# Self-attention phase: earlier normalisation and context statistics on the Vector engine, value projection moved to the other PSUM bank, Exp table loaded ahead of each batch

A Trainium2 kernel in raw Bass, reviewed for correctness before it was run.

## The reference

~~~python
import numpy as np
import jax
import jax.numpy as jnp
def _softmax(x, axis=-1):
    return jax.nn.softmax(x, axis=axis)
def _gelu(x):
    return jax.nn.gelu(x, approximate=True)
def _silu(x):
    return jax.nn.silu(x)
def _sigmoid(x):
    return jax.nn.sigmoid(x)
def _layernorm(x, axis=-1, eps=1e-05):
    m = jnp.mean(x, axis=axis, keepdims=True)
    v = jnp.var(x, axis=axis, keepdims=True)
    return (x - m) / jnp.sqrt(v + eps)
def _scatter_add(tgt, idx, src, axis=0):
    return tgt.at[idx].add(src)
def _segment_sum(src, seg, n):
    return jax.ops.segment_sum(src, seg, n)
kernel_name = 'mk_decoder_preln_d1_seqx_r4_a5c9f9'
def setup_inputs(seed: int=0):
    np.random.seed(seed)
    _w = jnp.asarray
    def _rec_inputs():
        import jax
        import jax.numpy as jnp
        _rk = jax.random.key(seed)
        x = 0.0002279 + 0.9999 * jax.random.normal(jax.random.fold_in(_rk, 1), (16, 256, 256), jnp.float32)
        _lenS = 256 - jax.random.randint(jax.random.fold_in(_rk, 7), (16,), 0, max(1, 256 // 4) + 1, jnp.int32)
        _lenS2 = 256 - jax.random.randint(jax.random.fold_in(_rk, 8), (16,), 0, max(1, 256 // 4) + 1, jnp.int32)
        _ctx_1024P = jax.random.normal(jax.random.fold_in(_rk, 11), (16, 16, 256), jnp.float32)
        _ctx_1024c = jax.random.dirichlet(jax.random.fold_in(_rk, 511), 0.3 * jnp.ones((16,), jnp.float32), (16, 256))
        _ctx_1024t = jnp.einsum('bsk,bkd->bsd', _ctx_1024c, _ctx_1024P)
        _ctx_1024t = _ctx_1024t * jax.lax.rsqrt(jnp.mean(jnp.square(_ctx_1024t)) + 1e-12) * 0.953939
        ctx_1024 = -7.10856e-05 + 0.999911 * (_ctx_1024t + 0.3 * jax.random.normal(jax.random.fold_in(_rk, 611), (16, 256, 256), jnp.float32))
        return (x, ctx_1024)
    x, ctx_1024 = _rec_inputs()
    def _L0_attn_setup():
        import jax, jax.numpy as jnp
        import numpy as np
        import math
        B, T, D = (2, 512, 256)
        N_HEADS = 16
        D_HEAD = D // N_HEADS
        def _rope_tables(t, d_head, dtype=jnp.float32):
            theta = 1.0 / 10000.0 ** (jnp.arange(0, d_head, 2, dtype=jnp.float32) / d_head)
            angles = jnp.outer(jnp.arange(t, dtype=jnp.float32), theta)
            angles = jnp.concatenate([angles, angles], axis=-1)
            return (jnp.cos(angles).astype(dtype), jnp.sin(angles).astype(dtype))
        def _rotate_half(x):
            half = x.shape[-1] // 2
            return jnp.concatenate([-x[..., half:], x[..., :half]], axis=-1)
        def _apply_rope(x, cos, sin):
            return x * cos[None, None] + _rotate_half(x) * sin[None, None]
        key = jax.random.key(seed)
        k1, k2, k3, k4 = jax.random.split(key, 4)
        s_in = 1.0 / math.sqrt(D)
        return {'x': jax.random.normal(k1, (B, T, D), dtype=jnp.float32), 'w_qkv': jax.random.normal(k2, (D, 3 * D), dtype=jnp.float32) * s_in, 'w_out': jax.random.normal(k3, (D, D), dtype=jnp.float32) * s_in, 'b_out': jax.random.normal(k4, (D,), dtype=jnp.float32) * 0.01}
    _L0_attn_all = _L0_attn_setup()
    _L0_attn_in = {k: v for k, v in _L0_attn_all.items() if k in ('w_qkv', 'w_out', 'b_out')}
    del _L0_attn_all
    def _L0_xattn_setup():
        import jax, jax.numpy as jnp
        import numpy as np
        EPS = 1e-05
        def layer_norm(x, w, b):
            mu = jnp.mean(x, axis=-1, keepdims=True)
            var = jnp.mean((x - mu) ** 2, axis=-1, keepdims=True)
            return (x - mu) * jax.lax.rsqrt(var + EPS) * w + b
        key = jax.random.key(seed)
        ks = jax.random.split(key, 8)
        b, Nx, Nz, D = (16, 1024, 64, 256)
        H, Dh = (8, 64)
        inner = H * Dh
        s = 1.0 / np.sqrt(D)
        return {'x': jax.random.normal(ks[0], (b, Nx, D), jnp.float32), 'latents': jax.random.normal(ks[1], (b, Nz, D), jnp.float32), 'ln_media_w': jnp.ones((D,), jnp.float32), 'ln_media_b': jnp.zeros((D,), jnp.float32), 'ln_lat_w': jnp.ones((D,), jnp.float32), 'ln_lat_b': jnp.zeros((D,), jnp.float32), 'Wq': jax.random.normal(ks[2], (D, inner), jnp.float32) * s, 'Wk': jax.random.normal(ks[3], (D, inner), jnp.float32) * s, 'Wv': jax.random.normal(ks[4], (D, inner), jnp.float32) * s, 'Wout': jax.random.normal(ks[5], (inner, D), jnp.float32) * (1.0 / np.sqrt(inner))}
    _L0_xattn_all = _L0_xattn_setup()
    _L0_xattn_in = {k: v for k, v in _L0_xattn_all.items() if k in ('ln_media_w', 'ln_media_b', 'ln_lat_w', 'ln_lat_b', 'Wq', 'Wk', 'Wv', 'Wout')}
    del _L0_xattn_all
    def _L0_ffn_setup():
        import jax, jax.numpy as jnp
        import numpy as np
        BS, L, D = (4, 512, 256)
        H, E, K = (8, 16, 2)
        HD = D // H
        I = 1024 // H
        key = jax.random.key(seed)
        ks = jax.random.split(key, 10)
        s = lambda k, shp, fan: jax.random.normal(k, shp, jnp.float32) / np.sqrt(fan)
        return {'x': jax.random.normal(ks[0], (BS, L, D), jnp.float32), 'Wm': s(ks[1], (D, D), D), 'bm': jnp.zeros((D,), jnp.float32), 'expert_emb': jax.random.normal(ks[2], (HD, E), jnp.float32), 'W1': s(ks[3], (E, HD, I), HD), 'b1': jnp.zeros((E, I), jnp.float32), 'W2': s(ks[4], (E, I, HD), I), 'b2': jnp.zeros((E, HD), jnp.float32), 'Wo': s(ks[5], (D, D), D), 'bo': jnp.zeros((D,), jnp.float32)}
    _L0_ffn_all = _L0_ffn_setup()
    _L0_ffn_in = {k: v for k, v in _L0_ffn_all.items() if k in ('Wm', 'bm', 'expert_emb', 'W1', 'b1', 'W2', 'b2', 'Wo', 'bo')}
    del _L0_ffn_all
    return {'x': x, 'ctx_1024': ctx_1024, 'L0_attn_w_qkv': _L0_attn_in['w_qkv'], 'L0_attn_w_out': _L0_attn_in['w_out'], 'L0_attn_b_out': _L0_attn_in['b_out'], 'L0_xattn_ln_media_w': _L0_xattn_in['ln_media_w'], 'L0_xattn_ln_media_b': _L0_xattn_in['ln_media_b'], 'L0_xattn_ln_lat_w': _L0_xattn_in['ln_lat_w'], 'L0_xattn_ln_lat_b': _L0_xattn_in['ln_lat_b'], 'L0_xattn_Wq': _L0_xattn_in['Wq'], 'L0_xattn_Wk': _L0_xattn_in['Wk'], 'L0_xattn_Wv': _L0_xattn_in['Wv'], 'L0_xattn_Wout': _L0_xattn_in['Wout'], 'L0_ffn_Wm': _L0_ffn_in['Wm'], 'L0_ffn_bm': _L0_ffn_in['bm'], 'L0_ffn_expert_emb': _L0_ffn_in['expert_emb'], 'L0_ffn_W1': _L0_ffn_in['W1'], 'L0_ffn_b1': _L0_ffn_in['b1'], 'L0_ffn_W2': _L0_ffn_in['W2'], 'L0_ffn_b2': _L0_ffn_in['b2'], 'L0_ffn_Wo': _L0_ffn_in['Wo'], 'L0_ffn_bo': _L0_ffn_in['bo']}
def reference(x, ctx_1024, L0_attn_w_qkv, L0_attn_w_out, L0_attn_b_out, L0_xattn_ln_media_w, L0_xattn_ln_media_b, L0_xattn_ln_lat_w, L0_xattn_ln_lat_b, L0_xattn_Wq, L0_xattn_Wk, L0_xattn_Wv, L0_xattn_Wout, L0_ffn_Wm, L0_ffn_bm, L0_ffn_expert_emb, L0_ffn_W1, L0_ffn_b1, L0_ffn_W2, L0_ffn_b2, L0_ffn_Wo, L0_ffn_bo):
    import jax
    import jax.numpy as jnp
    def _L0_attn_ref(x, w_qkv, w_out, b_out):
        import jax, jax.numpy as jnp
        import numpy as np
        import math
        B, T, D = (2, 512, 256)
        N_HEADS = 16
        D_HEAD = D // N_HEADS
        def _rope_tables(t, d_head, dtype=jnp.float32):
            theta = 1.0 / 10000.0 ** (jnp.arange(0, d_head, 2, dtype=jnp.float32) / d_head)
            angles = jnp.outer(jnp.arange(t, dtype=jnp.float32), theta)
            angles = jnp.concatenate([angles, angles], axis=-1)
            return (jnp.cos(angles).astype(dtype), jnp.sin(angles).astype(dtype))
        def _rotate_half(x):
            half = x.shape[-1] // 2
            return jnp.concatenate([-x[..., half:], x[..., :half]], axis=-1)
        def _apply_rope(x, cos, sin):
            return x * cos[None, None] + _rotate_half(x) * sin[None, None]
        b, t, d = x.shape
        qkv = x @ w_qkv
        qkv = qkv.reshape(b, t, 3, N_HEADS, D_HEAD)
        q = jnp.transpose(qkv[:, :, 0], (0, 2, 1, 3))
        k = jnp.transpose(qkv[:, :, 1], (0, 2, 1, 3))
        v = jnp.transpose(qkv[:, :, 2], (0, 2, 1, 3))
        cos, sin = _rope_tables(t, D_HEAD, x.dtype)
        q = _apply_rope(q, cos, sin)
        k = _apply_rope(k, cos, sin)
        scores = jnp.einsum('bhqd,bhkd->bhqk', q, k) / math.sqrt(D_HEAD)
        probs = jax.nn.softmax(scores, axis=-1)
        out = jnp.einsum('bhqk,bhkd->bhqd', probs, v)
        out = jnp.transpose(out, (0, 2, 1, 3)).reshape(b, t, d)
        return out @ w_out + b_out
    def _L0_xattn_ref(x, latents, ln_media_w, ln_media_b, ln_lat_w, ln_lat_b, Wq, Wk, Wv, Wout):
        import jax, jax.numpy as jnp
        import numpy as np
        EPS = 1e-05
        def layer_norm(x, w, b):
            mu = jnp.mean(x, axis=-1, keepdims=True)
            var = jnp.mean((x - mu) ** 2, axis=-1, keepdims=True)
            return (x - mu) * jax.lax.rsqrt(var + EPS) * w + b
        H, Dh = (8, 64)
        scale = Dh ** (-0.5)
        b, Nz, D = latents.shape
        xn = layer_norm(x, ln_media_w, ln_media_b)
        zn = layer_norm(latents, ln_lat_w, ln_lat_b)
        q = (zn @ Wq).reshape(b, Nz, H, Dh).transpose(0, 2, 1, 3)
        kv_in = jnp.concatenate([xn, zn], axis=1)
        F = kv_in.shape[1]
        k = (kv_in @ Wk).reshape(b, F, H, Dh).transpose(0, 2, 1, 3)
        v = (kv_in @ Wv).reshape(b, F, H, Dh).transpose(0, 2, 1, 3)
        sim = jnp.einsum('bhqd,bhfd->bhqf', q * scale, k)
        alphas = jax.nn.softmax(sim, axis=-1)
        out = jnp.einsum('bhqf,bhfd->bhqd', alphas, v)
        out = out.transpose(0, 2, 1, 3).reshape(b, Nz, H * Dh)
        return out @ Wout
    def _L0_ffn_ref(x, Wm, bm, expert_emb, W1, b1, W2, b2, Wo, bo):
        import jax, jax.numpy as jnp
        import numpy as np
        BS, L, D = (4, 512, 256)
        H, E, K = (8, 16, 2)
        HD = D // H
        I = 1024 // H
        bs, L_, d = x.shape
        h = x @ Wm + bm
        t = h.reshape(bs * L_ * H, HD)
        logits = t @ expert_emb
        w = jax.nn.softmax(logits, axis=-1)
        topw, topi = jax.lax.top_k(w, K)
        hmid = jax.nn.gelu(jnp.einsum('td,edi->tei', t, W1) + b1, approximate=False)
        eo = jnp.einsum('tei,eio->teo', hmid, W2) + b2
        sel = jnp.take_along_axis(eo, topi[:, :, None], axis=1)
        comb = (sel * topw[:, :, None]).sum(axis=1)
        out = comb.reshape(bs, L_, d)
        return out @ Wo + bo
    x = x + _L0_attn_ref(_layernorm(x, axis=-1), L0_attn_w_qkv, L0_attn_w_out, L0_attn_b_out)
    x = x + _L0_xattn_ref(ctx_1024, _layernorm(x, axis=-1), L0_xattn_ln_media_w, L0_xattn_ln_media_b, L0_xattn_ln_lat_w, L0_xattn_ln_lat_b, L0_xattn_Wq, L0_xattn_Wk, L0_xattn_Wv, L0_xattn_Wout)
    x = x + _L0_ffn_ref(_layernorm(x, axis=-1), L0_ffn_Wm, L0_ffn_bm, L0_ffn_expert_emb, L0_ffn_W1, L0_ffn_b1, L0_ffn_W2, L0_ffn_b2, L0_ffn_Wo, L0_ffn_bo)
    return x
_drawn_inputs = setup_inputs
def setup_inputs(seed=0):
    import zlib
    import numpy as np
    out = dict(_drawn_inputs(seed))
    spreads = {'L0_xattn_ln_media_w': (1.0, 0.2),
     'L0_xattn_ln_media_b': (0.0, 0.1),
     'L0_xattn_ln_lat_w': (1.0, 0.2),
     'L0_xattn_ln_lat_b': (0.0, 0.1),
     'L0_ffn_bm': (0.0, 0.1),
     'L0_ffn_b1': (0.0, 0.1),
     'L0_ffn_b2': (0.0, 0.1),
     'L0_ffn_bo': (0.0, 0.1)}
    factors = {'L0_attn_b_out': 3.251}
    for name, (base, spread) in spreads.items():
        noise = np.random.default_rng([zlib.crc32(name.encode()), seed]).standard_normal(out[name].shape)
        drawn = base * np.exp(spread * noise) if base else spread * noise
        out[name] = jnp.asarray(drawn.astype(out[name].dtype))
    for name, factor in factors.items():
        out[name] = (out[name] * factor).astype(out[name].dtype)
    return out
~~~

## The kernel before

This version passed the check below.

Parts that the change does not touch are left out, as marked.

~~~python
from contextlib import ExitStack
import numpy as np
import concourse.bass as bass
from concourse import mybir
F32 = mybir.dt.float32
F16 = mybir.dt.float16
ALU = mybir.AluOpType
ACT = mybir.ActivationFunctionType
AX = mybir.AxisListType.X
P = 128
B, S, D = 16, 256, 256
TILES = B * S // P
QT = S // P
EPS = 1e-5
H1, DH1 = 16, 16
H2, DH2 = 8, 64
INNER = H2 * DH2
KV = 2 * S
HF, HD, E, I = 8, 32, 16, 128
CH = 512
CHUNKS = B * S // CH
CT_ = CH // P
# ... lines 23 to 27 left out
class Env:
# ... lines 29 to 35 left out
    def sb(self, name, shape, dt=F32):
        return self.ctx.enter_context(self.nc.sbuf_tensor(f"{self.name}_{name}", shape, dt))
    def psum(self, name, banks=1):
        shape = [P, 512] if banks == 1 else [P, banks, 512]
        return self.ctx.enter_context(self.nc.psum_tensor(f"{self.name}_ps_{name}", shape, F32))
    def sem(self, name, credit=0):
        return Count(self.ctx.enter_context(self.nc.semaphore(f"{self.name}_{name}")), credit)
# ... lines 43 to 63 left out
Q_SCALE = K_SCALE = 16.0
S_SCALE = DH1 ** -0.5 / (Q_SCALE * K_SCALE)
def self_attention(nc, X, C, ident, x_raw, c_raw, qk_parts, x_in, context, ident_in, w_qkv, w_out, b_out, rope):
    PAIRS = H1 // 2
    HP = PAIRS // 2
    with Env(nc, "p1") as env:
# ... lines 70 to 78 left out
        xn = env.sb("xn", [P, QT, D])
        xnT = env.sb("xnT", [P, 2, S])
        rt = env.sb("rt", [P, 2, 2 * S])
        qkf = env.sb("qkf", [P, 2, S])
        parts = env.sb("parts", [P, 2, 2, S], F16)
        qs = env.sb("qs", [96, PAIRS, S], F16)
        ks = env.sb("ks", [96, PAIRS, 2, S], F16)
        v = env.sb("v", [P, QT, H1, 2 * DH1])
        prob = env.sb("prob", [P, 2, QT, 2, S])
        smax = env.sb("smax", [P, 2, QT, 2])
        nmax = env.sb("nmax", [P, 2, QT, 2])
        pT = env.sb("pT", [P, 8, 2, S])
        oT = env.sb("oT", [P, 4, S])
        rinv = env.sb("rinv", [P, 2 * QT * 4])
        on = env.sb("on", [P, QT, D])
        onT = env.sb("onT", [P, 2, S])
        res = env.sb("res", [P, QT, D])
        ps_s = [env.psum(f"s{i}") for i in range(2)]
        ps_t = [env.psum(f"t{i}") for i in range(2)]
        ps_o = env.psum("o")
        ps_p = [env.psum(f"p{i}") for i in range(2)]
        ps_m = env.psum("m")
        x_loaded, w_loaded, filled = env.sem("x_loaded"), env.sem("w_loaded"), env.sem("filled")
        stats, std_ready, step = env.sem("stats"), env.sem("std_ready"), env.sem("step")
        wrot_ready, c_loaded = env.sem("wrot_ready"), env.sem("c_loaded")
        xn_ready = env.sem("xn_ready")
        xnT_ps = env.sem("xnT_ps")
        xnT_ready = env.sem("xnT_ready")
        qk_ps = env.sem("qk_ps")
        qk_mul = env.sem("qk_mul", 2)
        qk_sum = env.sem("qk_sum", 2)
        hi_ready = env.sem("hi_ready")
# ... lines 111 to 114 left out
        v_ps = env.sem("v_ps", 1)
        v_ready = env.sem("v_ready", 1)
        s_ps = env.sem("s_ps", 16)
        smax_ready = env.sem("smax_ready")
        nmax_ready = env.sem("nmax_ready")
        exp_done = env.sem("exp_done", 4)
        pT_ps = env.sem("pT_ps", 4)
        pT_act = env.sem("pT_act", 1)
        pT_dve = env.sem("pT_dve", 1)
        o_ps = env.sem("o_ps", 2)
        oT_ready = env.sem("oT_ready", 1)
        o_tok = env.sem("o_tok", 2)
        rinv_ready = env.sem("rinv_ready")
        on_ready = env.sem("on_ready", 3)
        onT_ps = env.sem("onT_ps", 1)
        onT_ready = env.sem("onT_ready")
        out_ps = env.sem("out_ps", 2)
        res_ready = env.sem("res_ready", 1)
        x_done = env.sem("x_done")
        block = env.block()
        W_ALL = 16 * 6
        ROPE_STEP = (1, 2, 5, 6)
        @block.sync
        def _(sp):
            sp.sem_inc(stored.sem, stored.credit)
            xv = x_in.rearrange("b (t p) d -> p (b t) d", p=P)
            for n in range(4):
                sp.dma_start(X[:, 8 * n:8 * n + 8, :], xv[:, 8 * n:8 * n + 8, :]).then_inc(x_loaded.sem, 16)
            sp.dma_start(wqkv[:], w_qkv.rearrange("(k p) n -> p k n", p=P)).then_inc(w_loaded.sem, 16)
            sp.dma_start(cs[:], rope).then_inc(w_loaded.sem, 16)
            sp.dma_start(ident[:], ident_in).then_inc(w_loaded.sem, 16)
            sp.dma_start(wout[:], w_out.rearrange("(k p) n -> p k n", p=P)).then_inc(w_loaded.sem, 16)
            for t in range(QT):
                sp.dma_start(bout[:, t, :], b_out.rearrange("(a n) -> a n", a=1).broadcast_to([P, D])
                             ).then_inc(w_loaded.sem, 16)
            cv = context.rearrange("b (t p) d -> p (b t) d", p=P)
            for n in range(4):
                sp.dma_start(C[:, 8 * n:8 * n + 8, :], cv[:, 8 * n:8 * n + 8, :]).then_inc(c_loaded.sem, 16)
            sp.wait_ge(filled.sem, 2)
            def stack(b, n):
                half = n // 2
                pairs = slice(HP * half, HP * half + HP)
                sp.wait_ge(lo_ready.sem, lo_ready.at(4 * b + n + 1))
                sp.dma_start(qk_parts[n], parts[:, n % 2, :, :]).then_inc(stored.sem, 16)
                sp.wait_ge(stored.sem, stored.at(16 * (4 * b + n + 1)))
                sp.wait_ge(s_ps.sem, s_ps.at(16 * (b - 1) + 8 * half + 8))
                for r in range(3):
                    if n % 2 == 0:
                        src = qk_parts[n, :, (0, 0, 1)[r], :].rearrange("(u a) s -> a u s", u=HP)
                        sp.dma_start(qs[32 * r:32 * r + 32, pairs, :], src).then_inc(q_stacked.sem, 16)
                    else:
# ... lines 166 to 168 left out
                            sp.dma_start(ks[row:row + DH1, pairs, hh, :], src[hh]).then_inc(k_stacked.sem, 16)
                if n % 2 == 0:
                    sp.wait_ge(q_stacked.sem, q_stacked.at(48 * (2 * b + half + 1)))
                else:
                    sp.wait_ge(k_stacked.sem, k_stacked.at(96 * (2 * b + half + 1)))
            with sp.Fori(0, B) as b:
                for n in range(4):
                    stack(b, n)
        @block.vector
        def _(dve):
            for c in (qk_mul, pT_dve, on_ready, res_ready):
                dve.sem_inc(c.sem, c.credit)
            nc.vector.memset(v[:], 1.0).then_inc(filled.sem, 1)
            nc.vector.memset(ks[:], 0.0).then_inc(filled.sem, 1)
            dve.wait_ge(x_loaded.sem, 64)
            ln_statistics(nc, dve, env, lambda t: X[:, t, :], TILES, mv, stats)
            dve.wait_ge(stats.sem, 2 * TILES)
            nc.vector.tensor_scalar(var[:], mv[:, :, 1], EPS, None, ALU.add).then_inc(stats.sem, 1)
            dve.wait_ge(std_ready.sem, 1)
            refine_rsqrt(nc, dve, rstd[:], var[:], ntmp[:], step, 0)
            dve.wait_ge(w_loaded.sem, W_ALL)
            for half in range(2):
                for k in range(2):
                    src = wqkv[:, k, 0:2 * D].rearrange("p (h j) -> p h j", j=DH1)
                    dst = wrot[:, k, :].rearrange("p (h j) -> p h j", j=DH1)
                    nc.vector.tensor_copy(dst[:, :, 8 * half:8 * half + 8],
                                          src[:, :, 8 - 8 * half:16 - 8 * half]).then_inc(wrot_ready.sem, 1)
            def later_stats(b):
                for t in range(QT):
                    nc.vector.bn_stats(x_raw[:, bass.ds(QT * b + t, 1), :].rearrange("p a s -> p (a s)"),
                                       X[:, bass.ds(QT * b + t, 1), :].rearrange("p a d -> p (a d)"))
            def context_stats(b):
                for t in range(QT):
                    nc.vector.bn_stats(c_raw[:, bass.ds(QT * b + t, 1), :].rearrange("p a s -> p (a s)"),
                                       C[:, bass.ds(QT * b + t, 1), :].rearrange("p a d -> p (a d)"))
            def normalise(b):
                if not isinstance(b, int) or b > 0:
                    dve.wait_ge(xnT_ps.sem, xnT_ps.at(b))
# ... lines 207 to 211 left out
            def rope_mul(b, n):
                dve.wait_ge(qk_ps.sem, qk_ps.at(4 * b + n + 1))
                dve.wait_ge(qk_sum.sem, qk_sum.at(4 * b + n - 1))
                nc.vector.tensor_tensor(rt[:, n % 2, :], ps_p[n % 2][:], cs[:], ALU.mult).then_inc(qk_mul.sem, 1)
            def maxima(b, u):
                for qt in range(QT):
# ... lines 218 to 239 left out
                        on[:, :, cols].rearrange("p t (h j) -> p t h j", j=DH1),
                        blocks[:, rows, 0:DH1].rearrange("p (t h) j -> p t h j", t=QT),
                        rinv[:, rows].rearrange("p (t h) -> p t h", t=QT).unsqueeze(3).broadcast_to([P, QT, 4, DH1]),
                        ALU.mult)
                ins.then_inc(on_ready.sem, 1)
            def finish(b):
                dve.wait_ge(out_ps.sem, out_ps.at(b + 1))
                nc.vector.tensor_tensor(res[:], ps_m[:].rearrange("p (t d) -> p t d", t=QT), bout[:], ALU.add
                                        ).then_inc(res_ready.sem, 1)
                dve.wait_ge(res_ready.sem, res_ready.at(b + 1))
                nc.vector.tensor_tensor(X[:, bass.ds(QT * b, QT), :], X[:, bass.ds(QT * b, QT), :], res[:],
                                        ALU.add).then_inc(x_done.sem, 1)
            def body(b, before, more):
                for u in range(PAIRS):
                    maxima(b, u)
                    if u >= 1:
                        evacuate_pT(b, u - 1)
                    elif before:
                        evacuate_pT(b - 1, PAIRS - 1)
                    if before and u == 2:
                        over_sums(b - 1, 1)
                    if before and u == 4:
                        finish(b - 1)
                    if more and u in ROPE_STEP:
                        rope_mul(b + 1, ROPE_STEP.index(u))
                    if u == 3:
                        context_stats(b)
                    if u == 6:
                        over_sums(b, 0)
                if before:
                    dve.wait_ge(x_done.sem, x_done.at(b))
                    later_stats(b - 1)
            normalise(0)
            for n in range(4):
                rope_mul(0, n)
            normalise(1)
            dve.wait_ge(c_loaded.sem, 64)
            body(0, False, True)
            normalise(2)
            with dve.Fori(1, B - 2) as b:
                body(b, True, True)
                normalise(b + 2)
            body(B - 2, True, True)
            body(B - 1, True, False)
            evacuate_pT(B - 1, PAIRS - 1)
            over_sums(B - 1, 1)
            finish(B - 1)
            dve.wait_ge(x_done.sem, x_done.at(B))
            later_stats(B - 1)
        @block.gpsimd
        def _(pool):
            for c in (qk_sum, lo_ready):
                pool.sem_inc(c.sem, c.credit)
            def rope_add(b, n):
                pool.wait_ge(qk_mul.sem, qk_mul.at(4 * b + n + 1))
                pool.wait_ge(lo_ready.sem, lo_ready.at(4 * b + n - 1))
                nc.gpsimd.tensor_tensor(qkf[:, n % 2, :], rt[:, n % 2, 0:S], rt[:, n % 2, S:2 * S], ALU.add
                                        ).then_inc(qk_sum.sem, 1)
                pool.wait_ge(hi_ready.sem, hi_ready.at(4 * b + n + 1))
                nc.gpsimd.tensor_tensor(parts[:, n % 2, 1, :], qkf[:, n % 2, :], parts[:, n % 2, 0, :], ALU.subtract
                                        ).then_inc(lo_ready.sem, 1)
            with pool.Fori(0, B) as b:
                for n in range(4):
                    rope_add(b, n)
        @block.scalar
        def _(act):
            for c in (v_ready, exp_done, pT_act, oT_ready):
                act.sem_inc(c.sem, c.credit)
            act.wait_ge(stats.sem, 2 * TILES + 1)
            nc.scalar.activation(rstd[:], var[:], ACT.Sqrt).then_inc(std_ready.sem, 1)
            act.wait_ge(filled.sem, 1)
            def evacuate_xnT(b):
                act.wait_ge(xnT_ps.sem, xnT_ps.at(b + 1))
                act.wait_ge(v_ps.sem, v_ps.at(b))
                nc.scalar.activation(xnT[:], ps_m[:].rearrange("p (k s) -> p k s", k=2), ACT.Copy
                                     ).then_inc(xnT_ready.sem, 1)
            def high_part(b, n):
                act.wait_ge(qk_sum.sem, qk_sum.at(4 * b + n + 1))
                act.wait_ge(stored.sem, stored.at(16 * (4 * b + n - 1)))
                nc.scalar.activation(parts[:, n % 2, 0, :], qkf[:, n % 2, :], ACT.Copy).then_inc(hi_ready.sem, 1)
            def evacuate_v(b):
                act.wait_ge(v_ps.sem, v_ps.at(b + 1))
                act.wait_ge(o_ps.sem, o_ps.at(4 * b))
                for t in range(QT):
                    ins = nc.scalar.activation(v[:, t, :, 0:DH1],
                                               ps_p[0][:, t * D:(t + 1) * D].rearrange("p (h j) -> p h j", h=H1), ACT.Copy)
                ins.then_inc(v_ready.sem, 1)
            def exponentials(b, u):
                for qt in range(QT):
                    act.wait_ge(nmax_ready.sem, nmax_ready.at(16 * b + 2 * u + qt + 1))
                    act.wait_ge(pT_ps.sem, pT_ps.at(16 * b + 2 * u - 2))
                    for hh in range(2):
                        nc.scalar.activation(prob[:, u % 2, qt, hh, :], ps_s[qt][:, hh * S:(hh + 1) * S], ACT.Exp,
                                             scale=S_SCALE, bias=nmax[:, u % 2, qt, hh:hh + 1]
                                             ).then_inc(exp_done.sem, 1)
            def evacuate_pT(b, u):
                h = 2 * u
                act.wait_ge(pT_ps.sem, pT_ps.at(16 * b + h + 1))
                act.wait_ge(o_ps.sem, o_ps.at(4 * b + h // 4 - 1))
                nc.scalar.activation(pT[:, h % 8, :, :], ps_t[0][:].rearrange("p (k q) -> p k q", k=2),
                                     ACT.Copy).then_inc(pT_act.sem, 1)
            def evacuate_o(b, g):
                act.wait_ge(o_ps.sem, o_ps.at(4 * b + g + 1))
                act.wait_ge(o_tok.sem, o_tok.at(2 * (b - 1) + g // 2 + 1))
                nc.scalar.activation(oT[:, g, :], ps_o[:, 0:S], ACT.Copy).then_inc(oT_ready.sem, 1)
            def evacuate_onT(b):
                act.wait_ge(onT_ps.sem, onT_ps.at(b + 1))
                act.wait_ge(out_ps.sem, out_ps.at(b))
                nc.scalar.activation(onT[:], ps_m[:].rearrange("p (k s) -> p k s", k=2), ACT.Copy
                                     ).then_inc(onT_ready.sem, 1)
            def body(b, before, more):
                for u in range(PAIRS):
                    exponentials(b, u)
                    if u >= 1:
                        evacuate_pT(b, u - 1)
                    elif before:
                        evacuate_pT(b - 1, PAIRS - 1)
                    if more and u == 0:
                        evacuate_xnT(b + 1)
                    if before and u == 1:
                        evacuate_o(b - 1, 3)
                    if u == 1:
                        evacuate_v(b)
                    if before and u == 3:
                        evacuate_onT(b - 1)
                    if u in (3, 5, 7):
                        evacuate_o(b, u // 2 - 1)
                    if more and u - 1 in ROPE_STEP:
                        high_part(b + 1, ROPE_STEP.index(u - 1))
            evacuate_xnT(0)
            for n in range(4):
                high_part(0, n)
            body(0, False, True)
            with act.Fori(1, B - 1) as b:
                body(b, True, True)
            body(B - 1, True, False)
            evacuate_pT(B - 1, PAIRS - 1)
            evacuate_o(B - 1, 3)
            evacuate_onT(B - 1)
        @block.tensor
        def _(pe):
# ... lines 381 to 383 left out
            def transpose_xn(b):
                pe.wait_ge(xn_ready.sem, xn_ready.at(2 * b + 2))
                pe.wait_ge(on_ready.sem, on_ready.at(2 * b - 3))
                for t in range(QT):
                    for k in range(2):
                        ins = pe.transpose(ps_m[:, k * S + t * P:k * S + (t + 1) * P], xn[:, t, k * P:(k + 1) * P],
                                           ident[:])
                ins.then_inc(xnT_ps.sem, 1)
            def project_qk(b, n):
                pe.wait_ge(qk_mul.sem, qk_mul.at(4 * b + n - 1))
                if n == 0:
                    pe.wait_ge(xnT_ready.sem, xnT_ready.at(b + 1))
                    pe.wait_ge(v_ready.sem, v_ready.at(b))
                col = (n % 2) * D + (n // 2) * P
                for j, w in enumerate((wqkv, wrot)):
                    for k in range(2):
                        ins = pe.matmul(ps_p[n % 2][:, j * S:(j + 1) * S], w[:, k, col:col + P], xnT[:, k, :],
                                        start=(k == 0), stop=(k == 1), skip_group_check=True)
                ins.then_inc(qk_ps.sem, 1)
            def project_v(b):
                pe.wait_ge(qk_mul.sem, qk_mul.at(4 * b + 3))
                for t in range(QT):
                    for k in range(2):
                        ins = pe.matmul(ps_p[0][:, t * D:(t + 1) * D], xnT[:, k, t * P:(t + 1) * P],
                                        wqkv[:, k, 2 * D:3 * D], start=(k == 0), stop=(k == 1), skip_group_check=True)
                ins.then_inc(v_ps.sem, 1)
            def scores(b, u):
                half = u // HP
                if u % HP == 0:
                    pe.wait_ge(q_stacked.sem, q_stacked.at(48 * (2 * b + half + 1)))
                    pe.wait_ge(k_stacked.sem, k_stacked.at(96 * (2 * b + half + 1)))
                for qt in range(QT):
                    pe.wait_ge(exp_done.sem, exp_done.at(32 * b + 4 * u + 2 * qt - 2))
                    pe.matmul(ps_s[qt][:], qs[:, u, qt * P:(qt + 1) * P],
                              ks[:, u, :, :].rearrange("p h k -> p (h k)"), start=True, stop=True
                              ).then_inc(s_ps.sem, 1)
            def transpose_p(b, u):
                pe.wait_ge(exp_done.sem, exp_done.at(32 * b + 4 * u + 4))
                for hh in range(2):
                    read = pT_dve if hh else pT_act
                    pe.wait_ge(read.sem, read.at(8 * b + u))
                    for kt in range(2):
# ... lines 426 to 429 left out
            def values(b, g):
                if g == 0:
                    pe.wait_ge(v_ready.sem, v_ready.at(b + 1))
                pe.wait_ge(pT_act.sem, pT_act.at(8 * b + 2 * g + 2))
                pe.wait_ge(pT_dve.sem, pT_dve.at(8 * b + 2 * g + 2))
                pe.wait_ge(oT_ready.sem, oT_ready.at(4 * b + g))
                for kt in range(2):
                    for j in range(4):
# ... lines 438 to 441 left out
            def outputs_to_tokens(b, a):
                pe.wait_ge(oT_ready.sem, oT_ready.at(4 * b + 2 * a + 2))
                if a:
                    pe.wait_ge(xnT_ready.sem, xnT_ready.at(min(b + 3, B) if isinstance(b, int) else b + 3))
# ... lines 446 to 459 left out
            def project_out(b):
# ... lines 461 to 465 left out
                ins.then_inc(out_ps.sem, 1)
            def body(b, before, more):
                for u in range(PAIRS):
                    scores(b, u)
                    if u >= 1:
                        transpose_p(b, u - 1)
                    elif before:
                        transpose_p(b - 1, PAIRS - 1)
                    if u == 0:
                        project_v(b)
                    if more and u == 0:
                        transpose_xn(b + 1)
                    if before and u == 1:
                        values(b - 1, 3)
                    if before and u == 2:
                        outputs_to_tokens(b - 1, 1)
                    if before and u == 3:
                        transpose_on(b - 1)
                    if before and u == 4:
                        project_out(b - 1)
                    if u in (3, 5, 7):
                        values(b, u // 2 - 1)
                    if more and u in ROPE_STEP:
                        project_qk(b + 1, ROPE_STEP.index(u))
                    if u == 6:
# ... lines 491 to 493 left out
            for n in range(4):
                project_qk(0, n)
            body(0, False, True)
            with pe.Fori(1, B - 1) as b:
                body(b, True, True)
            body(B - 1, True, False)
            transpose_p(B - 1, PAIRS - 1)
            values(B - 1, 3)
# ... lines 502 to 504 left out
def cross_attention(nc, X, C, ident, x_raw, c_raw, media_w, media_b, lat_w, lat_b, Wq, Wk, Wv, Wout):
    PAIRS = H2 // 2
    KT = KV // P
    with Env(nc, "p2") as env:
# ... lines 509 to 532 left out
        ps_o = env.psum("o")
        ps_p = [env.psum(f"p{i}") for i in range(2)]
        ps_m = env.psum("m")
        loaded, zeroed = env.sem("loaded"), env.sem("zeroed")
# ... lines 537 to 548 left out
        nmax_ready = env.sem("nmax_ready")
        exp_done = env.sem("exp_done", 2)
        inv_ready = env.sem("inv_ready")
        prob_ready = env.sem("prob_ready")
        pT_ps = env.sem("pT_ps", 4)
        pT_act = env.sem("pT_act", 1)
        pT_dve = env.sem("pT_dve", 1)
        o_ps = env.sem("o_ps", 2)
# ... lines 557 to 560 left out
        LOADS = 16 * 12
# ... lines 562 to 570 left out
        def _(dve):
# ... lines 572 to 590 left out
            dve.wait_ge(step.sem, 14)
            def normalise(b):
                for a, src in enumerate((C, X)):
                    for t in range(QT):
# ... lines 595 to 599 left out
            def spread_k(b, j):
                dve.wait_ge(k_ps.sem, k_ps.at(4 * b + j + 1))
                dve.wait_ge(s_ps.sem, s_ps.at(16 * (b - 1) + 4 * j + 4))
                for hh in range(2):
                    r = slice(DH2 * hh, DH2 * hh + DH2)
                    nc.vector.tensor_copy(km[r, j, hh, :], ps_p[1][r, :]).then_inc(k_ready.sem, 1)
            def evacuate_v(b, t):
                dve.wait_ge(v_ps.sem, v_ps.at(4 * b + t + 1))
                dve.wait_ge(o_ps.sem, o_ps.at(4 * b))
                nc.vector.tensor_copy(v[:, t, :], ps_p[1][:]).then_inc(v_dve.sem, 1)
            def maxima(b, h):
                for qt in range(QT):
# ... lines 612 to 614 left out
            def divide(b, h):
                for qt in range(QT):
                    dve.wait_ge(exp_done.sem, exp_done.at(16 * b + 2 * h + qt + 1))
                    nc.vector.reciprocal(rinv[:, h % 2, qt:qt + 1], rsum[:, h % 2, qt:qt + 1]).then_inc(inv_ready.sem, 1)
                for qt in range(QT):
# ... lines 620 to 622 left out
            def evacuate_pT(b, h):
                dve.wait_ge(pT_ps.sem, pT_ps.at(16 * b + 2 * h + 2))
                dve.wait_ge(o_ps.sem, o_ps.at(4 * b + h // 2 - 1))
                nc.vector.tensor_copy(pT[:, h % 4, 2:4, :], ps_t[1][:].rearrange("p (k q) -> p k q", k=2)
                                      ).then_inc(pT_dve.sem, 1)
            def later_stats(b):
                for t in range(QT):
                    nc.vector.bn_stats(x_raw[:, bass.ds(QT * b + t, 1), :].rearrange("p a s -> p (a s)"),
                                       X[:, bass.ds(QT * b + t, 1), :].rearrange("p a d -> p (a d)"))
            def finish(b):
                dve.wait_ge(out_ps.sem, out_ps.at(b + 1))
                nc.vector.tensor_tensor(X[:, bass.ds(QT * b, QT), :], X[:, bass.ds(QT * b, QT), :],
                                        ps_m[:].rearrange("p (t d) -> p t d", t=QT), ALU.add).then_inc(x_done.sem, 1)
            def body(b, before, more):
                for u in range(10):
                    if 1 <= u <= 8:
# ... lines 639 to 651 left out
                if before:
                    dve.wait_ge(x_done.sem, x_done.at(b))
                    later_stats(b - 1)
            normalise(0)
# ... lines 656 to 665 left out
            finish(B - 1)
            dve.wait_ge(x_done.sem, x_done.at(B))
            later_stats(B - 1)
        @block.scalar
        def _(act):
# ... lines 671 to 684 left out
            def evacuate_q(b, j):
                act.wait_ge(q_ps.sem, q_ps.at(4 * b + j + 1))
                act.wait_ge(s_ps.sem, s_ps.at(16 * (b - 1) + 4 * j + 4))
                nc.scalar.activation(qT[:, j, :], ps_p[0][:, 0:S], ACT.Copy, scale=DH2 ** -0.5).then_inc(q_ready.sem, 1)
            def evacuate_v(b, t):
                act.wait_ge(v_ps.sem, v_ps.at(4 * b + t + 1))
                act.wait_ge(o_ps.sem, o_ps.at(4 * b))
                nc.scalar.activation(v[:, t, :], ps_p[0][:], ACT.Copy).then_inc(v_act.sem, 1)
            def exponentials(b, h):
                for qt in range(QT):
                    act.wait_ge(nmax_ready.sem, nmax_ready.at(16 * b + 2 * h + qt + 1))
                    act.wait_ge(pT_ps.sem, pT_ps.at(16 * b + 2 * h - 2))
                    nc.scalar.activation(prob[:, h % 2, qt, :], ps_s[qt][:], ACT.Exp, bias=nmax[:, h % 2, qt:qt + 1],
                                         accum_out=rsum[:, h % 2, qt:qt + 1]).then_inc(exp_done.sem, 1)
            def evacuate_pT(b, h):
                act.wait_ge(pT_ps.sem, pT_ps.at(16 * b + 2 * h + 1))
                act.wait_ge(o_ps.sem, o_ps.at(4 * b + h // 2 - 1))
                nc.scalar.activation(pT[:, h % 4, 0:2, :], ps_t[0][:].rearrange("p (k q) -> p k q", k=2),
                                     ACT.Copy).then_inc(pT_act.sem, 1)
            def evacuate_o(b, j):
                act.wait_ge(o_ps.sem, o_ps.at(4 * b + j + 1))
                act.wait_ge(out_ps.sem, out_ps.at(b))
                nc.scalar.activation(oT[:, j, :], ps_o[:, 0:S], ACT.Copy).then_inc(oT_ready.sem, 1)
            def body(b, more):
                for u in range(10):
                    if u >= 2:
# ... lines 711 to 730 left out
        def _(pe):
# ... lines 732 to 734 left out
            def transpose_xn(b, a):
                pe.wait_ge(xn_ready.sem, xn_ready.at(4 * b + 2 * a + 2))
                pe.wait_ge(x_done.sem, x_done.at(b - 1))
                pe.wait_ge(kvT_ready.sem, kvT_ready.at(4 * b + 2 * a))
                for t in range(QT):
# ... lines 740 to 768 left out
            def scores(b, h):
# ... lines 770 to 773 left out
                for qt in range(QT):
                    pe.wait_ge(exp_done.sem, exp_done.at(16 * b + 2 * h + qt - 1))
                    pe.matmul(ps_s[qt][:], qT[:, j, qt * P:(qt + 1) * P], km[:, j, h % 2, :], start=True, stop=True
                              ).then_inc(s_ps.sem, 1)
# ... lines 778 to 788 left out
            def values(b, j):
                if j == 0:
                    pe.wait_ge(v_act.sem, v_act.at(2 * b + 2))
                    pe.wait_ge(v_dve.sem, v_dve.at(2 * b + 2))
                pe.wait_ge(pT_act.sem, pT_act.at(8 * b + 2 * j + 2))
                pe.wait_ge(pT_dve.sem, pT_dve.at(8 * b + 2 * j + 2))
                pe.wait_ge(oT_ready.sem, oT_ready.at(4 * b + j))
                for kt in range(KT):
                    for hh in range(2):
# ... lines 798 to 801 left out
            def project_out(b):
                pe.wait_ge(oT_ready.sem, oT_ready.at(4 * b + 4))
                pe.wait_ge(kvT_ready.sem, kvT_ready.at(min(4 * b + 8, 4 * B) if isinstance(b, int) else 4 * b + 8))
                for t in range(QT):
# ... lines 806 to 808 left out
                ins.then_inc(out_ps.sem, 1)
            def body(b, before, more):
                for u in range(8):
                    scores(b, u)
# ... lines 813 to 837 left out
H_SCALE, W_SCALE = 16.0, 256.0
def ffn_input(nc, X, ident, x_raw, h_parts, gates_t, Wm, bm, expert_emb, rank):
    with Env(nc, "p3") as env:
# ... lines 841 to 855 left out
        G = CT_ * HF
# ... lines 857 to 888 left out
        LOADS = 16 * (2 + 2 + 4)
        TOP = 17
# ... lines 891 to 901 left out
        def _(dve):
# ... lines 903 to 910 left out
            dve.wait_ge(loaded.sem, LOADS)
            def normalise(c):
                for t in range(CT_):
                    nc.vector.tensor_scalar(xn[:, t, :], X[:, bass.ds(CT_ * c + t, 1), :].rearrange("p a d -> p (a d)"),
# ... lines 915 to 919 left out
            def select(c):
# ... lines 921 to 929 left out
                nc.vector.tensor_tensor(w[:], logits, wide(top[:]), ALU.subtract).then_inc(less_max.sem, 1)
                dve.wait_ge(exp_done.sem, exp_done.at(c + 1))
                then_wait(nc.vector.tensor_reduce(den[:], w[:], AX, ALU.add))
                then_wait(nc.vector.reciprocal(den[:], den[:]))
# ... lines 934 to 969 left out
        def _(act):
# ... lines 971 to 974 left out
            act.wait_ge(loaded.sem, LOADS)
            nc.scalar.activation(bias_s[:], bias[:], ACT.Copy, scale=H_SCALE).then_inc(std_ready.sem, 1)
            act.wait_ge(std_ready.sem, 2)
            def front(c):
                for k in range(2):
                    act.wait_ge(xnT_ps.sem, xnT_ps.at(2 * c + k + 1))
                    act.wait_ge(h_ps.sem, h_ps.at(2 * c))
                    nc.scalar.activation(xnT[:, k, :], ps_t[k][:], ACT.Copy).then_inc(xnT_ready.sem, 1)
                for m in range(2):
                    act.wait_ge(h_ps.sem, h_ps.at(2 * c + m + 1))
# ... lines 985 to 991 left out
                    act.wait_ge(hi_stored.sem, hi_stored.at(16 * c))
                    nc.scalar.activation(hi[:, m, :], hs[:, m, :], ACT.Copy).then_inc(hi_ready.sem, 1)
            def store_part(c, n, buf, ready, stored):
                act.wait_ge(ready.sem, ready.at(2 * c + 2))
                act.dma_start(h_parts[n].rearrange("(m p) t -> p m t", p=P)[:, :, bass.ds(CH * c, CH)], buf[:]
                              ).then_inc(stored.sem, 16)
            def body(c, more):
                act.wait_ge(less_max.sem, less_max.at(c + 1))
                nc.scalar.activation(w[:], w[:], ACT.Exp).then_inc(exp_done.sem, 1)
                store_part(c, 0, hi, hi_ready, hi_stored)
                store_part(c, 1, lo, lo_ready, lo_stored)
# ... lines 1003 to 1005 left out
                act.wait_ge(gT_stored.sem, gT_stored.at(16 * c))
                nc.scalar.activation(gT[:], ps_g[:], ACT.Copy).then_inc(gT_ready.sem, 1)
                act.wait_ge(gT_ready.sem, gT_ready.at(c + 1))
                act.dma_start(gates_t[:, bass.ds(CH * c, CH)], gT[:]).then_inc(gT_stored.sem, 16)
# ... lines 1010 to 1056 left out
def experts(nc, X, h_parts, gates_t, W1, b1, W2, b2, Wo, bo, fold_in, out):
    G4 = E // 4
    K1 = 3 * HD
    GROUPS = HF * G4
    with Env(nc, "p4") as env:
# ... lines 1062 to 1100 left out
        LOADS = 16 * (3 + 1 + 1 + 4 + 1 + 2 + 1)
        @block.sync
        def _(sp):
# ... lines 1104 to 1133 left out
            for r in range(3):
                sp.wait_ge(prep.sem, 3 + 2 * r)
                sp.dma_start(w1[K1 + r:K1 + r + 1, :, :], b1p[:, r, :].rearrange("a (e i) -> a e i", e=E)
                             ).then_inc(b1_placed.sem, 16)
            def body(c, before, more):
                for h in range(HF):
                    load_gates(c, h)
# ... lines 1141 to 1171 left out
        def _(dve):
# ... lines 1173 to 1204 left out
            def finish(c, n):
# ... lines 1206 to 1210 left out
                nc.vector.tensor_tensor(y[:, n, :, :], y[:, n, :, :], X[:, bass.ds(CT_ * c + 2 * n, 2), :], ALU.add
                                        ).then_inc(y_ready.sem, 1)
            def body(c, before):
                for n in range(GROUPS):
                    gate(c, n)
# ... lines 1216 to 1237 left out
        def _(pe):
# ... lines 1239 to 1268 left out
            def project_out(c, n):
# ... lines 1270 to 1275 left out
                ins.then_inc(y_ps.sem, 1)
            def body(c, before):
                for n in range(GROUPS):
                    up(c, 2 * n)
# ... lines 1280 to 1297 left out
def constants():
# ... lines 1299 to 1304 left out
    return {
# ... lines 1306 to 1308 left out
        "fold_in": np.tile(np.eye(HD, dtype=np.float32), (P // HD, 1)),
    }
def decoder(nc, x, ctx_1024, w_qkv, w_out, b_out, media_w, media_b, lat_w, lat_b, Wq, Wk, Wv, Wout,
            Wm, bm, expert_emb, W1, b1, W2, b2, Wo, bo, ident_in, rope, rank, fold_in, out):
    qk_parts = nc.dram_tensor("qk_parts", [4, P, 2, S], F16).ap()
    h_parts = nc.dram_tensor("h_parts", [2, D, B * S], F16).ap()
    gates_t = nc.dram_tensor("gates_t", [HF * E, B * S], F32).ap()
    with ExitStack() as ctx:
        X, ident, x_raw = (ctx.enter_context(nc.sbuf_tensor(name, shape, F32)) for name, shape in
                           (("X", [P, TILES, D]), ("ident", [P, P]), ("x_raw", [P, TILES, 6])))
        with nc.sbuf_tensor("C", [P, TILES, D], F32) as C, nc.sbuf_tensor("c_raw", [P, TILES, 6], F32) as c_raw:
# ... lines 1320 to 1323 left out
_INS = ["x", "ctx_1024", "L0_attn_w_qkv", "L0_attn_w_out", "L0_attn_b_out",
# ... lines 1325 to 1328 left out
def kernel(**inputs):
# ... lines 1330 to 1333 left out
    for name, a in [(n, inputs[n]) for n in _INS] + list(constants().items()):
        a = np.ascontiguousarray(a)
        arrays[f"in_{name}_dram"] = a
        args.append(nc.dram_tensor(f"in_{name}_dram", a.shape, mybir.dt.from_np(a.dtype), kind="ExternalInput").ap())
    args.append(nc.dram_tensor("out_0_dram", (B, S, D), F32, kind="ExternalOutput").ap())
# ... lines 1339 to 1342 left out
~~~

## The change

The change shortens the waits in the self-attention pipeline. The Vector engine normalises batch b+2 in the middle of body b instead of after it, and takes the context statistics at the first step. The value projection goes through `ps_p[1]`, so the first Q/K projection of the next batch no longer waits for the value evacuation. A one-element Exp on a scratch tile at the head of each Scalar body brings the Exp table in before the first real exponential needs it.

~~~diff
--- before.py
+++ after.py
@@ -89,8 +89,9 @@
         nmax = env.sb("nmax", [P, 2, QT, 2])
         pT = env.sb("pT", [P, 8, 2, S])
         oT = env.sb("oT", [P, 4, S])
         rinv = env.sb("rinv", [P, 2 * QT * 4])
+        warm = env.sb("warm", [P, 1])
         on = env.sb("on", [P, QT, D])
         onT = env.sb("onT", [P, 2, S])
         res = env.sb("res", [P, QT, D])
         ps_s = [env.psum(f"s{i}") for i in range(2)]
@@ -130,8 +131,9 @@
         onT_ready = env.sem("onT_ready")
         out_ps = env.sem("out_ps", 2)
         res_ready = env.sem("res_ready", 1)
         x_done = env.sem("x_done")
+        warmed = env.sem("warmed", 1)
         block = env.block()
         W_ALL = 16 * 6
         ROPE_STEP = (1, 2, 5, 6)
         @block.sync
@@ -149,9 +151,9 @@
                              ).then_inc(w_loaded.sem, 16)
             cv = context.rearrange("b (t p) d -> p (b t) d", p=P)
             for n in range(4):
                 sp.dma_start(C[:, 8 * n:8 * n + 8, :], cv[:, 8 * n:8 * n + 8, :]).then_inc(c_loaded.sem, 16)
-            sp.wait_ge(filled.sem, 2)
+            sp.wait_ge(filled.sem, 3)
             def stack(b, n):
                 half = n // 2
                 pairs = slice(HP * half, HP * half + HP)
                 sp.wait_ge(lo_ready.sem, lo_ready.at(4 * b + n + 1))
@@ -177,8 +179,9 @@
         @block.vector
         def _(dve):
             for c in (qk_mul, pT_dve, on_ready, res_ready):
                 dve.sem_inc(c.sem, c.credit)
+            nc.vector.memset(warm[:], 0.0).then_inc(filled.sem, 1)
             nc.vector.memset(v[:], 1.0).then_inc(filled.sem, 1)
             nc.vector.memset(ks[:], 0.0).then_inc(filled.sem, 1)
             dve.wait_ge(x_loaded.sem, 64)
             ln_statistics(nc, dve, env, lambda t: X[:, t, :], TILES, mv, stats)
@@ -248,9 +251,9 @@
                                         ).then_inc(res_ready.sem, 1)
                 dve.wait_ge(res_ready.sem, res_ready.at(b + 1))
                 nc.vector.tensor_tensor(X[:, bass.ds(QT * b, QT), :], X[:, bass.ds(QT * b, QT), :], res[:],
                                         ALU.add).then_inc(x_done.sem, 1)
-            def body(b, before, more):
+            def body(b, before, more, ahead):
                 for u in range(PAIRS):
                     maxima(b, u)
                     if u >= 1:
                         evacuate_pT(b, u - 1)
@@ -261,27 +264,27 @@
                     if before and u == 4:
                         finish(b - 1)
                     if more and u in ROPE_STEP:
                         rope_mul(b + 1, ROPE_STEP.index(u))
-                    if u == 3:
+                    if u == 0:
                         context_stats(b)
+                    if u == 3 and ahead:
+                        normalise(b + 2)
                     if u == 6:
                         over_sums(b, 0)
-                if before:
-                    dve.wait_ge(x_done.sem, x_done.at(b))
-                    later_stats(b - 1)
+                    if before and u == 7:
+                        dve.wait_ge(x_done.sem, x_done.at(b))
+                        later_stats(b - 1)
             normalise(0)
             for n in range(4):
                 rope_mul(0, n)
             normalise(1)
             dve.wait_ge(c_loaded.sem, 64)
-            body(0, False, True)
-            normalise(2)
+            body(0, False, True, True)
             with dve.Fori(1, B - 2) as b:
-                body(b, True, True)
-                normalise(b + 2)
-            body(B - 2, True, True)
-            body(B - 1, True, False)
+                body(b, True, True, True)
+            body(B - 2, True, True, False)
+            body(B - 1, True, False, False)
             evacuate_pT(B - 1, PAIRS - 1)
             over_sums(B - 1, 1)
             finish(B - 1)
             dve.wait_ge(x_done.sem, x_done.at(B))
@@ -302,13 +305,13 @@
                 for n in range(4):
                     rope_add(b, n)
         @block.scalar
         def _(act):
-            for c in (v_ready, exp_done, pT_act, oT_ready):
+            for c in (v_ready, exp_done, pT_act, oT_ready, warmed):
                 act.sem_inc(c.sem, c.credit)
             act.wait_ge(stats.sem, 2 * TILES + 1)
             nc.scalar.activation(rstd[:], var[:], ACT.Sqrt).then_inc(std_ready.sem, 1)
-            act.wait_ge(filled.sem, 1)
+            act.wait_ge(filled.sem, 2)
             def evacuate_xnT(b):
                 act.wait_ge(xnT_ps.sem, xnT_ps.at(b + 1))
                 act.wait_ge(v_ps.sem, v_ps.at(b))
                 nc.scalar.activation(xnT[:], ps_m[:].rearrange("p (k s) -> p k s", k=2), ACT.Copy
@@ -321,9 +324,9 @@
                 act.wait_ge(v_ps.sem, v_ps.at(b + 1))
                 act.wait_ge(o_ps.sem, o_ps.at(4 * b))
                 for t in range(QT):
                     ins = nc.scalar.activation(v[:, t, :, 0:DH1],
-                                               ps_p[0][:, t * D:(t + 1) * D].rearrange("p (h j) -> p h j", h=H1), ACT.Copy)
+                                               ps_p[1][:, t * D:(t + 1) * D].rearrange("p (h j) -> p h j", h=H1), ACT.Copy)
                 ins.then_inc(v_ready.sem, 1)
             def exponentials(b, u):
                 for qt in range(QT):
                     act.wait_ge(nmax_ready.sem, nmax_ready.at(16 * b + 2 * u + qt + 1))
@@ -346,9 +349,13 @@
                 act.wait_ge(onT_ps.sem, onT_ps.at(b + 1))
                 act.wait_ge(out_ps.sem, out_ps.at(b))
                 nc.scalar.activation(onT[:], ps_m[:].rearrange("p (k s) -> p k s", k=2), ACT.Copy
                                      ).then_inc(onT_ready.sem, 1)
+            def load_table(b):
+                act.wait_ge(warmed.sem, warmed.at(b))
+                nc.scalar.activation(warm[:], warm[:], ACT.Exp).then_inc(warmed.sem, 1)
             def body(b, before, more):
+                load_table(b)
                 for u in range(PAIRS):
                     exponentials(b, u)
                     if u >= 1:
                         evacuate_pT(b, u - 1)
@@ -392,20 +399,21 @@
             def project_qk(b, n):
                 pe.wait_ge(qk_mul.sem, qk_mul.at(4 * b + n - 1))
                 if n == 0:
                     pe.wait_ge(xnT_ready.sem, xnT_ready.at(b + 1))
+                if n == 1:
                     pe.wait_ge(v_ready.sem, v_ready.at(b))
                 col = (n % 2) * D + (n // 2) * P
                 for j, w in enumerate((wqkv, wrot)):
                     for k in range(2):
                         ins = pe.matmul(ps_p[n % 2][:, j * S:(j + 1) * S], w[:, k, col:col + P], xnT[:, k, :],
                                         start=(k == 0), stop=(k == 1), skip_group_check=True)
                 ins.then_inc(qk_ps.sem, 1)
             def project_v(b):
-                pe.wait_ge(qk_mul.sem, qk_mul.at(4 * b + 3))
+                pe.wait_ge(qk_mul.sem, qk_mul.at(4 * b + 4))
                 for t in range(QT):
                     for k in range(2):
-                        ins = pe.matmul(ps_p[0][:, t * D:(t + 1) * D], xnT[:, k, t * P:(t + 1) * P],
+                        ins = pe.matmul(ps_p[1][:, t * D:(t + 1) * D], xnT[:, k, t * P:(t + 1) * P],
                                         wqkv[:, k, 2 * D:3 * D], start=(k == 0), stop=(k == 1), skip_group_check=True)
                 ins.then_inc(v_ps.sem, 1)
             def scores(b, u):
                 half = u // HP
~~~

## The check

The check is the build for the chip, then a run in the instruction-level simulator with its race detector on. The run must end, and the outputs must be finite and agree with the reference within bounds. The ways it can end:

A. it passes
B. a data race: two accesses to the same memory (SBUF, PSUM or DRAM) that nothing orders, a PSUM bank conflict among them
C. a semaphore race: a wait that different increments can meet, or an increment or clear that is not ordered with a wait and can change what the wait sees
D. deadlock or hang: instructions wait on each other for ever, whether the build finds the cycle, the simulator stops, or the run times out
E. NaN or inf turns up in an output or on the way
F. wrong values: finite, but they differ from the reference by more than the check allows
G. a read of memory that was never written or still holds another tile's data, or an access out of bounds
H. the build refuses the kernel: no space, an operand or instruction that the hardware rules do not allow, or a check of the builder such as low-precision accumulation
I. the chip stops the program with an error

## The review, before the run

**Scratch tile `warm`.** The Vector engine writes it once, with `memset(warm[:], 0.0)`. Scalar then runs `nc.scalar.activation(warm[:], warm[:], ACT.Exp)` once per body.

Ordering is sound. `act.wait_ge(filled.sem, 2)` covers the warm and v memsets, which are the first two increments in Vector order. `warmed` has credit 1, and trip b waits for b+1. By then the credit and b completions have arrived, so the in-place read after write is ordered. The final value is 17 and there is no self-deadlock.

The numbers are the problem, because input and output are the same tile and nothing resets it. `load_table` runs at b = 0, then b = 1..14 in the `Fori`, then b = 15, which makes sixteen times. Starting from 0:
- b=0 gives 1
- b=1 gives 2.718
- b=2 gives 15.15
- b=3 gives about 3.81e6
- b=4 gives exp(3.81e6), far above the fp32 limit near exp(88.7), so inf

Every later trip keeps inf. No other instruction reads `warm`, so the decoder output is untouched. The instruction itself still produces a non-finite result in the fifth batch. This place deserves the least trust.

**`filled`.** There are now three increments: warm, v, ks. `sp.wait_ge(filled.sem, 3)` still covers the ks memset before the DMAs into `ks`. Scalar's 2 still covers v. Safe.

**Bank `ps_p[1]`.**
- `project_v(b)` writes it after `qk_mul.at(4 * b + 4)`, so `rope_mul(b, 3)`, the last reader of that bank, is done.
- `evacuate_v(b)` reads the same bank after `v_ps.at(b + 1)`.
- The next writer is `project_qk(b+1, 1)`. It waits for `v_ready.at(b + 1)` under `if n == 1`, and for `qk_mul` at 4(b+1), which is `rope_mul(b, 3)`.

**Bank `ps_p[0]`.** It now carries only n = 0 and n = 2. `project_qk(b+1, 0)` waits for `qk_mul` at 4b+3, which is `rope_mul(b, 2)`. Dropping the `v_ready` wait there is correct, since v is no longer in that bank.

**Progress of the stronger `project_v` wait.** `rope_mul(b, 3)` runs in Vector body b-1 at u=6. It needs `project_qk(b, 3)`, which Tensor issues at u=6 of the same body, ahead of `project_v(b)` at u=0 of body b. It also needs `qk_sum` of (b,1), which depends on high parts and stores already issued. For b=0 all four `rope_mul` calls are in the prologue. No cycle.

**`xn` reuse.** `normalise(b + 2)` at u=3 waits for `xnT_ps.at(b + 2)`, the end of `transpose_xn(b+1)` at Tensor u=0. Vector has already passed `maxima(b, 3)`, which needs scores that Tensor issues after that transpose, so the wait cannot block. `transpose_xn(b+1)` needs `normalise(b+1)`, done at u=3 of body b-1 or in the prologue. The trips cover 0, 1, then 2 in body 0, then 3..15 for b = 1..13. That is sixteen in all, none doubled.

**X and the statistics.** `normalise(b+2)` reads rows that `finish(b-1)` does not write. `later_stats(b-1)` keeps its place at the end of the body, behind `x_done.at(b)`. `context_stats` only reads C, and `c_loaded` is awaited before body 0. Safe.

**`xnT`.** `evacuate_xnT(b+1)` still waits for `v_ps.at(b + 1)`, so `project_v(b)` has read the old batch. Safe.

**Space and build.** `warm` costs 4 bytes per partition and `warmed` one semaphore. The visible phase-one tiles plus X and C come to roughly 126 KiB, against about 208 KiB usable by the Trainium skill's SBUF page. Shapes and dtypes are ordinary.

**Residual doubt.** If only the final outputs were tested for finiteness, the inf in `warm` would be harmless and the version would pass. A check on instruction results stops at b=4.

Chances: A 0.14, B 0.03, C 0.01, D 0.03, E 0.76, F 0.01, G 0.01, H 0.01, I 0.00.

Forecast: E

## The result

The version produced NaN or inf.

~~~text
NonfiniteError: dt.float32@p1_warm_set:[[1, 128], [1, 1]]_acted has 128 nonfinite elements, 100%
~~~

## The repair

A later version passed the same check. Against the failing version:

~~~diff
--- before.py
+++ after.py
@@ -84,19 +84,19 @@
         qs = env.sb("qs", [96, PAIRS, S], F16)
         ks = env.sb("ks", [96, PAIRS, 2, S], F16)
         v = env.sb("v", [P, QT, H1, 2 * DH1])
         prob = env.sb("prob", [P, 2, QT, 2, S])
         smax = env.sb("smax", [P, 2, QT, 2])
         nmax = env.sb("nmax", [P, 2, QT, 2])
         pT = env.sb("pT", [P, 8, 2, S])
         oT = env.sb("oT", [P, 4, S])
         rinv = env.sb("rinv", [P, 2 * QT * 4])
-        warm = env.sb("warm", [P, 1])
+        warm = env.sb("warm", [P, 2])
         on = env.sb("on", [P, QT, D])
         onT = env.sb("onT", [P, 2, S])
         res = env.sb("res", [P, QT, D])
         ps_s = [env.psum(f"s{i}") for i in range(2)]
         ps_t = [env.psum(f"t{i}") for i in range(2)]
         ps_o = env.psum("o")
         ps_p = [env.psum(f"p{i}") for i in range(2)]
         ps_m = env.psum("m")
         x_loaded, w_loaded, filled = env.sem("x_loaded"), env.sem("w_loaded"), env.sem("filled")
@@ -346,19 +346,19 @@
                 act.wait_ge(o_tok.sem, o_tok.at(2 * (b - 1) + g // 2 + 1))
                 nc.scalar.activation(oT[:, g, :], ps_o[:, 0:S], ACT.Copy).then_inc(oT_ready.sem, 1)
             def evacuate_onT(b):
                 act.wait_ge(onT_ps.sem, onT_ps.at(b + 1))
                 act.wait_ge(out_ps.sem, out_ps.at(b))
                 nc.scalar.activation(onT[:], ps_m[:].rearrange("p (k s) -> p k s", k=2), ACT.Copy
                                      ).then_inc(onT_ready.sem, 1)
             def load_table(b):
                 act.wait_ge(warmed.sem, warmed.at(b))
-                nc.scalar.activation(warm[:], warm[:], ACT.Exp).then_inc(warmed.sem, 1)
+                nc.scalar.activation(warm[:, 1:2], warm[:, 0:1], ACT.Exp).then_inc(warmed.sem, 1)
             def body(b, before, more):
                 load_table(b)
                 for u in range(PAIRS):
                     exponentials(b, u)
                     if u >= 1:
                         evacuate_pT(b, u - 1)
                     elif before:
                         evacuate_pT(b - 1, PAIRS - 1)
                     if more and u == 0:
~~~

## Which parts matter

Each of these was run through the same check:

- only the part of the repair at lines 93 to 93 (from `warm = env.sb("warm", [P, 1])`) of the failing version: produced NaN or inf, as before
- only the part of the repair at lines 355 to 355 (from `nc.scalar.activation(warm[:], warm[:], ACT.Exp).then_inc(warmed.sem, 1`) of the failing version: was refused by the build ("IndexError: slice (Some(1), Some(2), None) for dimension 1 is out of range [0, 1] for [128, 1] /   line 307, in self_attention: @block.scalar /   line 379, in _: body(0, False, True)")

## Why

**The fault.** The tile `warm` is one column wide, `warm = env.sb("warm", [P, 1])`. It is set once, by `nc.vector.memset(warm[:], 0.0)` in the Vector prologue. The Scalar engine then runs this at the head of every body:

`nc.scalar.activation(warm[:], warm[:], ACT.Exp).then_inc(warmed.sem, 1)`

Input and output are the same bytes, and nothing resets them. Each call therefore takes the exponential of the previous call's result. `load_table(b)` is the first statement of `body`. That body runs for b = 0, for b = 1 to 14 in `act.Fori(1, B - 1)`, and for b = 15, which makes sixteen calls.

Starting from 0, the tile holds:
- after b = 0: 1
- after b = 1: 2.718
- after b = 2: 15.15
- after b = 3: about 3.81e6
- after b = 4: the exponential of 3.81e6. fp32 runs out near an argument of 88.7, so the result is inf.

**The message.** It names `p1_warm_set` with a pattern of 128 partitions by one element, and reports "128 nonfinite elements, 100%". That fits: the memset gave every partition the same value, so all 128 overflow in the same call. The suffix `_acted` fits the result of an activation. The message prints no trip number; b = 4 comes from the count above.

**What was not at fault.** The iteration is properly ordered. `act.wait_ge(filled.sem, 2)` covers the memset, and `warmed`, with its credit of 1, makes each call wait for the one before. The semaphore makes the chain exact and does nothing about its growth.

**The repair.** It has two lines:
- `nc.scalar.activation(warm[:, 1:2], warm[:, 0:1], ACT.Exp)` is the cure. Column 0 is only read after the memset and stays 0, so every call computes exp(0) = 1 into column 1.
- `warm = env.sb("warm", [P, 2])` makes room for the second column. It cures nothing by itself.

The runs of the parts agree. With only the wider tile, the call still covers `warm[:]` in place, both columns grow in the same way, and the run gave NaN or inf as before. With only the new call, the build refused it: slice 1 to 2 is out of range for `[128, 1]`. Neither line is enough alone, and both together passed.

This is a cure and not a silenced check, because the values are now constant and finite in every trip. The Exp call still stands at the head of each body, so its purpose is kept. The unchanged memset of `warm[:]` covers the new column as well. The `warmed` wait now orders repeated writes of column 1.

**The rest of the change.** The repair leaves these untouched, and the repaired version passed with them in place:
- the value projection in `ps_p[1]`
- the `v_ready` wait moved to `n == 1`
- `normalise(b + 2)` at u = 3
- `context_stats` at u = 0
- the `filled` counts

They have nothing to do with the failure.

**Not settled.** No run shows whether the outputs of the failing version would have matched the reference had the simulator gone on. No run shows how much time the early Exp saves.

## On a chip

The checker is the only thing shown to object. The name `warm` enters with this change and its uses all stand in the diff, where nothing but the Exp itself reads it, so inf there cannot reach the output. The Trainium skill's ScalarE page says an ACTIVATE costs the same per element whatever the function and that Exp maps +Inf to +Inf, and nothing shown says that a nonfinite result stops the chip; no chip run is shown.

## The review in hindsight

The review was right in both letter and cause. The deciding step was the sentence "input and output are the same tile and nothing resets it", followed by iterating the value with real numbers, call by call, until the fifth of the sixteen passed the fp32 limit.

It also kept two questions apart. It closed the ordering first, with the `filled` count and the `warmed` credit, and did not let a correct semaphore stand in for a correct value. It noted that no other instruction reads `warm`, and put its main doubt on whether the check looks at intermediate results. The message settles that: the simulator objected to the activation's own result.

The bank, `xn` and wait-count arguments are borne out in so far as the repaired version passed with all of that code unchanged.

## What to carry to other kernels

When a change adds a dummy or warm-up instruction, iterate its value over every trip of the loop, even if no other instruction reads the result. An in-place call whose tile is set only before the loop is a recurrence, and ordering it with a semaphore does not bound it. Give such an instruction a constant input and a separate output, and check that the tile is wide enough for both.
